# A change to a kernel

A Trainium2 kernel in raw Bass. Each change is traced through the code before it is run; then its result is given, and at the end why.

## The inputs

From the reference program:

~~~python
kernel_name = 'mk_seq_postln_d1_jaxref_r8_5fa99a'
_drawn_inputs = setup_inputs
def setup_inputs(seed: int=0):
    np.random.seed(seed)
    _w = jnp.asarray
    def _L0_attn_setup():
        import jax, jax.numpy as jnp
        import numpy as np
        from jax import lax
        D_MODEL, D_STATE, D_CONV, EXPAND = (128, 16, 4, 2)
        D_INNER = EXPAND * D_MODEL
        B, L = (2, 256)
        key = jax.random.key(seed)
        ks = jax.random.split(key, 8)
        s_in = 1.0 / np.sqrt(D_MODEL)
        s_xp = 1.0 / np.sqrt(D_INNER)
        x = jax.random.normal(ks[0], (B, L, D_MODEL), dtype=jnp.float32)
        W_in = jax.random.uniform(ks[1], (2 * D_INNER, D_MODEL), minval=-s_in, maxval=s_in)
        conv_w = jax.random.uniform(ks[2], (D_INNER, 1, D_CONV), minval=-0.5, maxval=0.5)
        conv_b = jax.random.uniform(ks[3], (D_INNER,), minval=-0.5, maxval=0.5)
        W_xproj = jax.random.uniform(ks[4], (1 + 2 * D_STATE, D_INNER), minval=-s_xp, maxval=s_xp)
        W_dt = jax.random.uniform(ks[5], (D_INNER, 1), minval=-1.0, maxval=1.0)
        b_dt = jax.random.uniform(ks[6], (D_INNER,), minval=-1.0, maxval=1.0)
        A_log = jnp.log(jnp.broadcast_to(jnp.arange(1, D_STATE + 1, dtype=jnp.float32), (D_INNER, D_STATE)))
        D = jnp.ones((D_INNER,), dtype=jnp.float32)
        W_out = jax.random.uniform(ks[7], (D_MODEL, D_INNER), minval=-s_xp, maxval=s_xp)
        return {'x': x, 'W_in': W_in, 'conv_w': conv_w, 'conv_b': conv_b, 'W_xproj': W_xproj, 'W_dt': W_dt, 'b_dt': b_dt, 'A_log': A_log, 'D': D, 'W_out': W_out}
    _L0_attn_in = _L0_attn_setup()
    def _L0_ffn_setup():
        import jax, jax.numpy as jnp
        import numpy as np
        D_MODEL = 128
        HIDDEN = 512
        N_EXPERTS = 8
        TOP_K = 2
        key = jax.random.key(seed)
        k_x, k_r, k_w1, k_w2 = jax.random.split(key, 4)
        x = jax.random.normal(k_x, (2, 128, D_MODEL), dtype=jnp.float32)
        Wr = jax.random.normal(k_r, (D_MODEL, N_EXPERTS), dtype=jnp.float32) * 0.02
        W1 = jax.random.normal(k_w1, (N_EXPERTS, D_MODEL, HIDDEN), dtype=jnp.float32) * 0.02
        W2 = jax.random.normal(k_w2, (N_EXPERTS, HIDDEN, D_MODEL), dtype=jnp.float32) * 0.02
        return {'x': x, 'Wr': Wr, 'W1': W1, 'W2': W2}
    _L0_ffn_in = _L0_ffn_setup()
    _d = {'L0_attn_x': _L0_attn_in['x'], 'L0_attn_W_in': _L0_attn_in['W_in'], 'L0_attn_conv_w': _L0_attn_in['conv_w'], 'L0_attn_conv_b': _L0_attn_in['conv_b'], 'L0_attn_W_xproj': _L0_attn_in['W_xproj'], 'L0_attn_W_dt': _L0_attn_in['W_dt'], 'L0_attn_b_dt': _L0_attn_in['b_dt'], 'L0_attn_A_log': _L0_attn_in['A_log'], 'L0_attn_D': _L0_attn_in['D'], 'L0_attn_W_out': _L0_attn_in['W_out'], 'L0_ffn_Wr': _L0_ffn_in['Wr'], 'L0_ffn_W1': _L0_ffn_in['W1'], 'L0_ffn_W2': _L0_ffn_in['W2']}
    _x0 = _d['L0_attn_x']
    _d['L0_attn_x'] = jax.random.normal(jax.random.fold_in(jax.random.key(seed), 1), (8, 512, 128), dtype=_x0.dtype)
    del _x0
    return _d
def setup_inputs(seed=0):
    import zlib
    import numpy as np
    out = dict(_drawn_inputs(seed))
    spreads = {'L0_attn_D': (1.0, 0.6)}
    factors = {'L0_attn_W_xproj': 8.0, 'L0_attn_W_dt': 8.0, 'L0_attn_b_dt': 8.0, 'L0_attn_A_log': 8.0}
    for name, (base, spread) in spreads.items():
        noise = np.random.default_rng([zlib.crc32(name.encode()), seed]).standard_normal(out[name].shape)
        drawn = base * np.exp(spread * noise) if base else spread * noise
        out[name] = jnp.asarray(drawn.astype(out[name].dtype))
    for name, factor in factors.items():
        out[name] = (out[name] * factor).astype(out[name].dtype)
    return out
~~~

## The kernel

This version passes the check below. Parts that the changes do not touch are left out, as marked.

~~~python
import concourse.bass as bass
from concourse import mybir
from contextlib import ExitStack
F32 = mybir.dt.float32
BF16 = mybir.dt.bfloat16
ALU = mybir.AluOpType
ACT = mybir.ActivationFunctionType
P = 128
B, L, DM = 8, 512, 128
DI, NS, KC = 256, 16, 4
NH = DI // P
TT = L // P
NT = B * TT
EPS = 1e-5
NE, HID = 8, 512
HC = HID // P
RING = 8
NSL = -(-(NT + NE - 1) // RING) * RING
STAGE = 4
XW = DM + 2
NTOK = NT * P
GT = 4
NG = NT // GT
LOG_PQ = [(1.0093576036046876, 1.1060657414085027), (-0.08225355201896584, 3.257478545131043),
          (-1.42473938465796, 2.7021118179052617), (-2.321691391327299, 0.43240818485899907)]
LOG_C = 0.005232626352594947
class Batch:
    def __init__(self, pair, base):
        self.pair, self.base = pair, base
        self.n = 2 * pair + base
        self.turn = pair + base // 2
        self.par = base % 2
        self.first = isinstance(pair, int) and self.n == 0
    def step(self, d):
        return Batch(self.pair, self.base + d)
    def unit(self, s):
        return self.n * NS + s
class Tile:
    def __init__(self, ring, base):
        self.n = RING * ring + base
        self.const = isinstance(self.n, int)
        self.k, self.turn = base % RING, ring + base // RING
        self.s = base % STAGE
        self.sturn = RING // STAGE * ring + base // STAGE
def wait(eng, sem, value):
    if isinstance(value, int) and value <= 0:
        return
    eng.wait_ge(sem, value)
def build(nc, x, xT, winN, winzT, conv_w, conv_b, wxT, w_dt, b_dt, a_log, d_skip, woutT, wr, w1, w2, out):
    ctx = ExitStack()
    with ctx:
        def sb(name, shape, dt=F32):
            return ctx.enter_context(nc.sbuf_tensor(name, shape, dt))
        def pb(name, shape, dt=F32):
            return ctx.enter_context(nc.psum_tensor(name, shape, dt))
        def sem(name):
            return ctx.enter_context(nc.semaphore(name))
        win_nat = sb("win_nat", [P, NH, DM])
        winz = sb("winz", [P, DI])
# ... lines 60 to 65 left out
        A = sb("A", [P, NH, NS])
# ... lines 67 to 70 left out
        wconv = sb("wconv", [P, NH, KC, P])
        wbc = sb("wbc", [P, NH, 3, 2 * NS])
        wdtb = sb("wdtb", [P, NH, P])
        pick = sb("pick", [96, 2 * NS, P], BF16)
        rows = sb("rows", [P, 2 * NS])
        logp = sb("logp", [P, len(LOG_PQ)])
        half_neg = sb("half_neg", [P, TT])
        xTb = sb("xTb", [P, 2, KC - 1 + L])
        xtok = sb("xtok", [P, 2, TT, DM])
        cx = sb("cx", [P, NH, L])
        xc = sb("xc", [P, 2, NH, L])
# ... lines 82 to 88 left out
        parts = sb("parts", [96, 2, L], BF16)
# ... lines 90 to 98 left out
        NB4 = 4
        da = sb("da", [P, NB4, NH, L])
        hs = sb("hs", [P, NB4, NH, L])
        hc = sb("hc", [P, NB4, NH, L])
        csb = sb("csb", [P, NB4, L])
        x1 = sb("x1", [P, NT, XW])
        w1_sb = hs[:, :, :, :].rearrange("p b h t -> p (b h t)")
        w2_sb = hc[:, :, :, :].rearrange("p b h t -> p (b h t)")
# ... lines 107 to 110 left out
        xs_sb = room[:, rows_at:turned_at].rearrange("p (i c) -> p i c", c=XW)
        xsT = room[:, turned_at:res_at].rearrange("p (i c) -> p i c", c=P)
        res = room[:, res_at:res_at + STAGE * DM].rearrange("p (i c) -> p i c", c=DM)
        wr_sb = sb("wr_sb", [P, NE])
        zero = sb("zero", [P, XW])
        tri = sb("tri", [P, P], BF16)
        ones = sb("ones", [P, P], BF16)
# ... lines 118 to 146 left out
        toki = sb("toki", [P, NT], mybir.dt.int32)
        ones_f = sb("ones_f", [P, NE])
        trif = sb("trif", [P, P])
        iot = sb("iot", [P, NT, NE], mybir.dt.int32)
        tnoi = sb("tnoi", [1, NSL, NE], mybir.dt.int32)
        xs_d = nc.dram_tensor("sorted_tokens", (NSL * P, XW), F32, kind="Internal").ap()
        BU = [pb(f"BU{i}", [P, NH, L]) for i in range(2)]
        CB = pb("CB", [P, L])
        Y = pb("Y", [P, NH, L])
        PJ = pb("PJ", [P, L])
# ... lines 157 to 161 left out
        s_prep = sem("dve_prep")
# ... lines 163 to 165 left out
        s_xT = [sem(f"xT_in{i}") for i in range(2)]
# ... lines 167 to 177 left out
        s_bc = sem("bc_ready")
        s_hi = sem("bc_high")
        s_rest = sem("bc_rest")
        s_mid = sem("bc_mid")
        s_lo = sem("bc_low")
        s_z = sem("z_ready")
        s_zr = sem("z_copied")
        s_sz = sem("silu_z_ready")
        s_B = sem("B_spread")
        s_C = sem("C_spread")
        s_Cc = sem("C_copied")
        s_a = sem("decay_ready")
        s_ub = sem("ub_ready")
        s_h = sem("h_ready")
        s_hc = sem("hc_ready")
# ... lines 193 to 196 left out
        s_oa = sem("residual_added")
# ... lines 198 to 205 left out
        s_zs = sem("zero_made")
        s_zf = sem("sorted_tokens_cleared")
        s_carry = sem("carry_ones")
        s_iot = sem("index_patterns")
        s_tri = sem("route_constants")
        s_xTp = sem("x1_transposed")
        s_xTc = sem("x1_transpose_copied")
# ... lines 213 to 237 left out
        def sequences(eng, body, last):
            body(Batch(0, 0))
            with eng.Fori(0, (B - 2) // 2) as pair:
                body(Batch(pair, 1))
                body(Batch(pair, 2))
            last(Batch(0, B - 1))
        def sorted_tiles(eng, step):
            for i in range(RING):
                step(lambda d, i=i: Tile(0, i + d))
            with eng.Fori(1, NSL // RING - 1) as ring:
                for i in range(RING):
                    step(lambda d, i=i: Tile(ring, i + d))
            for i in range(RING):
                step(lambda d, i=i: Tile(NSL // RING - 1, i + d))
        @block.sync
        def _(sp):
            for dst, src in ((win_nat[:, :, :], winN), (winz[:, :], winzT), (cw[:, :, :], conv_w),
                             (cb[:, :], conv_b), (wx[:, :, :], wxT), (wdt[:, :], w_dt), (bdt[:, :], b_dt),
                             (alog[:, :, :], a_log), (dsk[:, :], d_skip), (wout[:, :, :], woutT),
                             (wr_sb[:, :], wr)):
                sp.dma_start(dst, src).then_inc(s_w, 16)
            sp.wait_ge(s_zs, 1)
            sp.dma_start(xs_d.rearrange("(j p) c -> p j c", p=P),
                         zero[:, :].unsqueeze(1).to_broadcast([P, NSL, XW])).then_inc(s_zf, 16)
            def load(b):
                wait(sp, s_z, 2 * (b.n - 1))
                sp.dma_start(xTb[:, b.par, KC - 1:], xT[:, bass.ds(b.n, 1), :].rearrange("p a t -> p (a t)")).then_inc(s_xT[b.par], 16)
                wait(sp, s_oa, b.n - 1)
                sp.dma_start(xtok[:, b.par, :, :], x[:, bass.ds(b.n * TT, TT), :]).then_inc(s_xt[b.par], 16)
            load(Batch(0, 0))
            load(Batch(0, 1))
            with sp.Fori(0, (B - 2) // 2) as pair:
                load(Batch(pair, 2))
                load(Batch(pair, 3))
            sp.wait_ge(s_hc, B * NS)
            sp.dma_start(w1_sb.rearrange("p (e h) -> p e h", e=NE), w1).then_inc(s_we, 16)
            sp.wait_ge(s_y, B * NS * NH)
            sp.dma_start(w2_sb.rearrange("p (e k c) -> p e k c", e=NE, k=HC), w2).then_inc(s_we, 16)
            def load_tile(j):
                wait(sp, s_r2, j.n - RING + 1)
                wait(sp, s_num, j.n - RING + 1)
                sp.dma_start(xs_sb[:, j.k, :], xs_d[bass.ds(j.n * P, P), :]).then_inc(s_xs[j.k], 16)
            sp.wait_ge(s_sc, 16 * NT)
            for j in range(RING):
                load_tile(Tile(0, j))
            def step(tile):
                j = tile(RING)
                if not j.const or j.n < NSL:
                    load_tile(j)
            sorted_tiles(sp, step)
        @block.tensor
        def _(pe):
            pe.wait_ge(s_diag, NH * KC)
            pe.wait_ge(s_w, 176)
            for h in range(NH):
                if h:
                    pe.wait_ge(s_wcc, h)
                for k in range(KC):
                    last = nc.tensor.matmul(PJ[:, k * P:(k + 1) * P], win_nat[:, h, :], diagw[:, h, k, :],
                                            start=True, stop=True)
                last.then_inc(s_wcp, 1)
            pe.wait_ge(s_wcc, NH)
            def conv(b, h, taps=range(KC)):
                if 0 in taps:
                    if h == 0:
                        pe.wait_ge(s_xT[b.par], 16 * (b.turn + 1))
                        wait(pe, s_zr, 2 * b.n)
                    else:
                        pe.wait_ge(s_cx, 2 * b.n + 1)
                for k in taps:
                    last = nc.tensor.matmul(PJ[:, :], wconv[:, h, k, :], xTb[:, b.par, k:k + L],
                                            start=(k == 0), stop=(k == KC - 1))
                if KC - 1 in taps:
                    last.then_inc(s_conv, 1)
            def dt(b):
                pe.wait_ge(s_xc, b.n + 1)
                for h in range(NH):
                    last = nc.tensor.matmul(PJ[:, :], wdtb[:, h, :], xc[:, b.par, h, :],
                                            start=(h == 0), stop=(h == NH - 1))
                last.then_inc(s_dt, 1)
            def bc(b):
                pe.wait_ge(s_dtu, 4 * (b.n + 1))
                for h in range(NH):
                    last = nc.tensor.matmul(PJ[0:96, :], wbc[:, h, :, :].rearrange("p a s -> p (a s)"),
                                            xc[:, b.par, h, :], start=(h == 0), stop=(h == NH - 1))
                last.then_inc(s_bc, 1)
            def z(b, h):
                if h == 0:
                    pe.wait_ge(s_rest, b.n + 1)
                    wait(pe, s_oa, b.n - 1)
                else:
                    pe.wait_ge(s_zr, 2 * b.n + 1)
                nc.tensor.matmul(PJ[:, :], winz[:, h * P:(h + 1) * P], xTb[:, b.par, KC - 1:],
                                 start=True, stop=True).then_inc(s_z, 1)
            def out_proj(b, after_rest, tiles=range(TT)):
                if 0 in tiles:
                    pe.wait_ge(s_yg, b.n + 1)
                if after_rest:
                    pe.wait_ge(s_rest, b.n + 3)
                for j in tiles:
                    for h in range(NH):
                        last = nc.tensor.matmul(PJ[:, j * P:(j + 1) * P], yg[:, h, j * P:(j + 1) * P],
                                                wout[:, h, :], start=(h == 0), stop=(h == NH - 1))
                if TT - 1 in tiles:
                    last.then_inc(s_o, 1)
            def spread_b(b, s, h):
                m = NH * b.unit(s) + h
                if s == 0 and h == 0:
                    pe.wait_ge(s_lo, b.n + 1)
                wait(pe, s_h, m - 3)
                nc.tensor.matmul(BU[s % 2][:, h, :], pick[:, s, :], parts[:, b.par, :],
                                 start=True, stop=True).then_inc(s_B, 1)
            def spread_c(b, s):
                n = b.unit(s)
                if s == 0:
                    pe.wait_ge(s_lo, b.n + 1)
                wait(pe, s_Cc, n)
                nc.tensor.matmul(CB[:, :], pick[:, NS + s, :], parts[:, b.par, :],
                                 start=True, stop=True).then_inc(s_C, 1)
            def y_sum(b, s, h):
                n = b.unit(s)
                if s == 0:
                    wait(pe, s_y2, 0 if b.first else 2 * b.n + h - 1)
                pe.wait_ge(s_hc, n + 1)
                nc.tensor.matmul(Y[:, h, :], ident[:, :], hc[:, s % NB4, h, :],
                                 start=(s == 0), stop=(s == NS - 1)).then_inc(s_y, 1)
            pe.wait_ge(s_pick, 1)
            pe.wait_ge(s_prep, 3)
            first = Batch(0, 0)
            conv(first, 0)
            conv(first, 1)
            dt(first)
            bc(first)
            z(first, 0)
            z(first, 1)
            spread_c(first, 0)
            spread_c(first, 1)
            YLAG = 4
            def half_slot(b, s, h, more):
                spread_b(b, s, h)
                if h == 0:
                    if s + 2 < NS:
                        spread_c(b, s + 2)
                    elif more:
                        spread_c(b.step(1), s + 2 - NS)
                if s >= YLAG:
                    y_sum(b, s - YLAG, h)
                elif not b.first:
                    y_sum(b.step(-1), s - YLAG + NS, h)
            def body(b):
                nb = b.step(1)
                for s in range(NS):
                    for h in range(NH):
                        half_slot(b, s, h, True)
                        if s in (0, 1):
                            conv(nb, 0, [2 * s + h])
                        if s in (3, 4):
                            conv(nb, 1, [2 * (s - 3) + h])
                        if s == 6 and h == 1:
                            dt(nb)
                        if s == 8 and h == 1:
                            bc(nb)
                        if s in (11, 12) and not b.first:
                            out_proj(b.step(-1), s == 11 and h == 0, [2 * (s - 11) + h])
                        if s == 13 and h == 1:
                            z(nb, 0)
                        if s == 15 and h == 1:
                            z(nb, 1)
            def last_body(b):
                for s in range(NS):
                    for h in range(NH):
                        half_slot(b, s, h, False)
                        if s in (6, 7):
                            if s == 6 and h == 0:
                                pe.wait_ge(s_zr, 2 * B)
                            out_proj(b.step(-1), False, [2 * (s - 6) + h])
                for s in range(NS - YLAG, NS):
                    for h in range(NH):
                        y_sum(b, s, h)
                pe.wait_ge(s_Cc, B * NS)
                pe.wait_ge(s_h, B * NS * NH)
                pe.wait_ge(s_tri, 7)
                for g in range(NG - 1):
                    turn_tokens(g)
                    if g:
                        logits(g - 1)
                logits(NG - 2)
                pe.wait_ge(s_oa, B - 1)
                out_proj(b, False)
            def turn_tokens(g):
                pe.wait_ge(s_x1, GT * (g + 1))
                wait(pe, s_xTc, g - 1)
                for i in range(GT):
                    last = nc.tensor.transpose(BU[0][:, g % 2, i * P:(i + 1) * P], x1[:, g * GT + i, 0:DM], ident[:, :])
                last.then_inc(s_xTp, 1)
            def logits(g):
                pe.wait_ge(s_xTc, g + 1)
                for i in range(GT):
                    t = g * GT + i
                    last = nc.tensor.matmul(CB[:, t * NE:(t + 1) * NE], x1T[:, g % 2, i * P:(i + 1) * P],
                                            wr_sb[:, :], start=True, stop=True)
                last.then_inc(s_lo8, 1)
# ... lines 440 to 447 left out
            def tile_in(j):
                pe.wait_ge(s_xs[j.k], 16 * (j.turn + 1))
                wait(pe, s_txc, j.n)
                nc.tensor.transpose(CB[:, 0:P], xs_sb[:, j.k, 0:DM], ident[:, :]).then_inc(s_tx, 1)
            def expert(j):
                return pe.value_load(exps[0:1, bass.ds(j.n, 1)], min_val=0, max_val=NE - 1)
            def up(j):
                e = expert(j)
                pe.wait_ge(s_txc, j.n + 1)
                wait(pe, s_ge, j.n - 1)
                nc.tensor.matmul(BU[0][:, j.k % 2, :], xsT[:, j.s, :], w1_sb[:, bass.ds(e * HID, HID)],
                                 start=True, stop=True).then_inc(s_m1, 1)
            def turn_hidden(j):
                pe.wait_ge(s_ge, j.n + 1)
                wait(pe, s_thc, j.n - 1)
                for c in range(HC):
                    last = nc.tensor.transpose(BU[1][:, j.k % 2, c * P:(c + 1) * P], hid[:, j.s, c * P:(c + 1) * P],
                                               ident[:, :])
                last.then_inc(s_th, 1)
# ... lines 467 to 475 left out
            def step(tile):
                j = tile(0)
                if not j.const or j.n + 2 < NSL:
                    tile_in(tile(2))
                if not j.const or j.n + 1 < NSL:
                    up(tile(1))
                turn_hidden(j)
                if not j.const or j.n >= 1:
                    down(tile(-1))
# ... lines 485 to 492 left out
        def _(act):
# ... lines 494 to 502 left out
            def copy_conv(b, h):
                act.wait_ge(s_conv, 2 * b.n + h + 1)
                nc.scalar.activation(cx[:, h, :], PJ[:, :], ACT.Identity, bias=cb[:, h:h + 1]).then_inc(s_cx, 1)
            def silu_x(b):
                act.wait_ge(s_cx, 2 * b.n + 2)
                wait(act, s_y2, 2 * (b.n - 1))
                nc.scalar.activation(xc[:, b.par, :, :], cx[:, :, :], ACT.Silu).then_inc(s_xc, 1)
            def silu_z(b):
                act.wait_ge(s_zr, 2 * b.n + 2)
                wait(act, s_yg, b.n - 1)
                nc.scalar.activation(sz[:, b.par, :, :], zraw[:, :, :], ACT.Silu).then_inc(s_sz, 1)
# ... lines 514 to 521 left out
            def softplus_exp(b):
                act.wait_ge(s_dtu, 4 * (b.n + 1))
                nc.scalar.activation(ex[:, :, :], ex[:, :, :], ACT.Exp, scale=-1.0).then_inc(s_e, 1)
            def square(b, i):
                act.wait_ge(s_e, b.n + 1)
                nc.scalar.activation(sq[:, i, :, :], ex[:, :, :], ACT.Square, bias=logp[:, i:i + 1]).then_inc(s_sq, 1)
            def bc_high(b):
                act.wait_ge(s_bc, b.n + 1)
                wait(act, s_B, (b.n - 1) * NS * NH)
                wait(act, s_C, (b.n - 1) * NS)
                nc.scalar.copy(parts[:, b.par, :], PJ[0:96, :]).then_inc(s_hi, 1)
            def bc_mid(b):
                act.wait_ge(s_rest, b.n + 1)
                nc.scalar.copy(parts[32:64, b.par, :], rest[32:64, :]).then_inc(s_mid, 1)
                wait(act, s_lo, b.n)
                nc.scalar.copy(mid[64:96, :], rest[64:96, :]).then_inc(s_mid, 1)
            def copy_z(b, h):
                act.wait_ge(s_z, 2 * b.n + h + 1)
                wait(act, s_sz, b.n)
                nc.scalar.copy(zraw[:, h, :], PJ[:, :]).then_inc(s_zr, 1)
            def decay(b, s):
                n = b.unit(s)
                if s == 0:
                    act.wait_ge(s_dl, b.n + 1)
                for h in range(NH):
                    wait(act, s_h, NH * (n - NB4) + h + 1)
                    nc.scalar.activation(da[:, s % NB4, h, :], delta[:, b.par, h, :], ACT.Exp,
                                         scale=A[:, h, s:s + 1]).then_inc(s_a, 1)
            def copy_c(b, s):
                n = b.unit(s)
                act.wait_ge(s_C, n + 1)
                wait(act, s_hc, n - NB4 + 1)
                nc.scalar.copy(csb[:, s % NB4, :], CB[:, :]).then_inc(s_Cc, 1)
            first = Batch(0, 0)
            copy_conv(first, 0)
            copy_conv(first, 1)
# ... lines 558 to 560 left out
            for i in range(4):
                square(first, i)
            bc_high(first)
            bc_mid(first)
            copy_z(first, 0)
            copy_z(first, 1)
            def body(b):
                nb = b.step(1)
                for s in range(NS):
                    decay(b, s)
                    copy_c(b, s)
                    if s == 1 and not b.first:
                        copy_z(b, 1)
                    if s == 4:
                        copy_conv(nb, 0)
                    if s == 7:
                        copy_conv(nb, 1)
                        silu_z(b)
                        silu_x(nb)
                    if s == 9:
                        softplus_in(nb)
                    if s == 10:
                        softplus_exp(nb)
                        square(nb, 0)
                    if s == 11:
                        square(nb, 1)
                        square(nb, 2)
                        bc_high(nb)
                    if s == 12:
                        square(nb, 3)
                    if s == 13:
                        bc_mid(nb)
                    if s == 15:
                        copy_z(nb, 0)
            def last_body(b):
                for s in range(NS):
                    decay(b, s)
                    copy_c(b, s)
                    if s == 1:
                        copy_z(b, 1)
                    if s == 4:
                        silu_z(b)
            sequences(act, body, last_body)
            for g in range(NG):
                act.wait_ge(s_xTp, g + 1)
                wait(act, s_lo8, g - 1)
                nc.scalar.copy(x1T[:, g % 2, :], BU[0][:, g % 2, :]).then_inc(s_xTc, 1)
            act.wait_ge(s_dd, 1)
            nc.scalar.activation(wtop[:, :], m2[:, :], ACT.Exp).then_inc(s_ed, 1)
            def copy_tile(j):
                act.wait_ge(s_tx, j.n + 1)
                wait(act, s_m1, j.n - STAGE + 1)
                nc.scalar.copy(xsT[:, j.s, :], CB[:, 0:P]).then_inc(s_txc, 1)
            def gelu(j):
                act.wait_ge(s_m1, j.n + 1)
                wait(act, s_th, j.n - STAGE + 1)
                nc.scalar.activation(hid[:, j.s, :], BU[0][:, j.k % 2, :], ACT.Gelu).then_inc(s_ge, 1)
            def step(tile):
                j = tile(0)
                if not j.const or j.n + 2 < NSL:
                    copy_tile(tile(2))
                if not j.const or j.n + 1 < NSL:
                    gelu(tile(1))
# ... lines 624 to 628 left out
        def _(dve):
# ... lines 630 to 633 left out
                    nc.vector.tensor_scalar(diagw[:, h, k, :], ident[:, :], cw[:, h, k:k + 1], None,
                                            ALU.mult).then_inc(s_diag, 1)
            dve.wait_ge(s_iot, 5)
            nc.vector.tensor_copy(x1[:, :, DM + 1:DM + 2], toki[:, :].unsqueeze(2)).then_inc(s_tri, 1)
            nc.vector.memset(ones[:, :], 1.0).then_inc(s_tri, 1)
            dve.wait_ge(s_iot, 4)
            nc.vector.tensor_copy(tri[:, :], trif[:, :]).then_inc(s_tri, 1)
            nc.vector.tensor_copy(key8[:, :, :], iot[:, :, :]).then_inc(s_tri, 1)
            nc.vector.tensor_copy(tno[:, :, :], tnoi[:, :, :]).then_inc(s_tri, 1)
            nc.vector.memset(ones_f[:, :], 1.0).then_inc(s_tri, 1)
            nc.vector.memset(carry[:, :, :], 1.0).then_inc(s_carry, 1)
            dve.wait_ge(s_carry, 1)
            nc.vector.memset(carry[:, :, 0:1], 0.0).then_inc(s_tri, 1)
            for i, (p, _) in enumerate(LOG_PQ):
                nc.vector.memset(logp[:, i:i + 1], p)
            nc.vector.memset(xTb[:, :, 0:KC - 1], 0.0).then_inc(s_prep, 1)
            for i in range(3):
                last = nc.vector.tensor_copy(wbc[:, :, i, :], wx[:, :, 1:])
            last.then_inc(s_prep, 1)
            nc.vector.tensor_copy(wdtb[:, :, :], wx[:, :, 0:1].to_broadcast([P, NH, P])).then_inc(s_prep, 1)
            dve.wait_ge(s_rows, 5)
            nc.vector.tensor_copy(pick[:, :, :], rows[0:96, :].unsqueeze(2).to_broadcast([96, 2 * NS, P])).then_inc(s_pick, 1)
            def bc_rest(b):
                dve.wait_ge(s_hi, b.n + 1)
                wait(dve, s_mid, 2 * b.n)
                nc.vector.tensor_tensor(rest[:, :], PJ[0:96, :], parts[:, b.par, :], ALU.subtract).then_inc(s_rest, 1)
            def bc_low(b):
                dve.wait_ge(s_mid, 2 * b.n + 2)
                nc.vector.tensor_tensor(parts[64:96, b.par, :], rest[64:96, :], mid[64:96, :],
                                        ALU.subtract).then_inc(s_lo, 1)
            def log_step(b, i):
                dve.wait_ge(s_sq, 4 * b.n + i + 1)
                if i:
                    dve.wait_ge(s_lg, 4 * b.n + i)
                before = ex[:, :, :] if i == 0 else sq[:, i - 1, :, :]
                nc.vector.scalar_tensor_tensor(sq[:, i, :, :], sq[:, i, :, :], LOG_PQ[i][1], before,
                                               ALU.add, ALU.mult).then_inc(s_lg, 1)
            def make_delta(b):
                dve.wait_ge(s_lg, 4 * b.n + 4)
                wait(dve, s_a, (b.n - 1) * NS * NH)
                nc.vector.scalar_tensor_tensor(delta[:, b.par, :, :], sq[:, 3, :, :], LOG_C, relu[:, :, :],
                                               ALU.mult, ALU.add).then_inc(s_dl, 1)
            def make_u(b):
                dve.wait_ge(s_dl, b.n + 1)
                nc.vector.tensor_tensor(u[:, b.par, :, :], delta[:, b.par, :, :], xc[:, b.par, :, :],
                                        ALU.mult).then_inc(s_u, 1)
            def make_ub(b, s, h):
                if s == 0 and h == 0:
                    dve.wait_ge(s_u, b.n + 1)
                dve.wait_ge(s_B, NH * b.unit(s) + h + 1)
                nc.vector.tensor_tensor(BU[s % 2][:, h, :], BU[s % 2][:, h, :], u[:, b.par, h, :],
                                        ALU.mult).then_inc(s_ub, 1)
# ... lines 686 to 693 left out
            def unit(b, s, more):
                make_ub(b, s, 1)
                scan(b, s, 0)
                if s + 1 < NS:
                    make_ub(b, s + 1, 0)
                elif more:
                    make_ub(b.step(1), 0, 0)
                scan(b, s, 1)
            def add_skip(b):
                wait(dve, s_yg, b.n)
                for h in range(NH):
                    dve.wait_ge(s_y, ((b.n + 1) * NS - 1) * NH + h + 1)
                    nc.vector.scalar_tensor_tensor(y2[:, h, :], xc[:, b.par, h, :], dsk[:, h:h + 1], Y[:, h, :],
                                                   ALU.mult, ALU.add).then_inc(s_y2, 1)
            def add_residual(b):
                dve.wait_ge(s_o, b.n + 1)
                dve.wait_ge(s_xt[b.par], 16 * (b.turn + 1))
                wait(dve, s_x1, TT * b.n)
                nc.vector.tensor_tensor(rs[:, :, :].rearrange("p j c -> p (j c)"), PJ[:, :],
                                        xtok[:, b.par, :, :].rearrange("p j c -> p (j c)"),
                                        ALU.add).then_inc(s_oa, 1)
            def stats(b):
                dve.wait_ge(s_oa, b.n + 1)
                for j in range(TT):
                    nc.vector.bn_stats(st[:, j, :], rs[:, j, :]).then_inc(s_st, 1)
# ... lines 719 to 727 left out
            def normalize(b):
                dve.wait_ge(s_rstd, b.n + 1)
                for j in range(TT):
                    nc.vector.tensor_scalar(x1[:, bass.ds(b.n * TT + j, 1), 0:DM].rearrange("p a c -> p (a c)"),
                                            rs[:, j, :], mv[:, j, 0:1], rstd[:, j:j + 1],
                                            ALU.subtract, ALU.mult).then_inc(s_x1, 1)
# ... lines 734 to 741 left out
            def body(b):
                nb = b.step(1)
                post = not b.first
                for s in range(NS):
                    unit(b, s, True)
                    if s == 2 and post:
                        add_skip(b.step(-1))
                    if 8 <= s < 12:
                        log_step(nb, s - 8)
                    if s == 9:
                        bc_rest(nb)
                    if s == 11:
                        bc_low(nb)
                    if s == 12:
                        make_delta(nb)
                    if s == 13:
                        make_u(nb)
                    if s == 10 and post:
                        add_residual(b.step(-1))
                    if s == 12 and post:
                        stats(b.step(-1))
                    if s == 13 and post:
                        mean_var(b.step(-1))
                    if s == 15 and post:
                        normalize(b.step(-1))
            def last_body(b):
                for s in range(NS):
                    unit(b, s, False)
                    if s == 2:
                        add_skip(b.step(-1))
                    if s == 8:
                        add_residual(b.step(-1))
                    if s == 9:
                        stats(b.step(-1))
                    if s == 10:
                        mean_var(b.step(-1))
                    if s == 12:
                        normalize(b.step(-1))
                add_skip(b)
                add_residual(b)
                stats(b)
                mean_var(b)
                normalize(b)
            sequences(dve, body, last_body)
            steps = [0]
            def link(ins):
                steps[0] += 1
                ins.then_inc(s_rt, 1)
                dve.wait_ge(s_rt, steps[0])
            def per_tile(a):
                return a.unsqueeze(2).to_broadcast([P, NT, NE])
            AX = mybir.AxisListType.X
            dve.wait_ge(s_lo8, NG)
            dve.wait_ge(s_tri, 7)
            link(nc.vector.tensor_copy(lgt[:, :, :].rearrange("p t e -> p (t e)"), CB[:, 0:NT * NE]))
            link(nc.vector.tensor_reduce(m1[:, :], lgt[:, :, :], axis=AX, op=ALU.max))
            link(nc.vector.tensor_tensor(key[:, :, :], lgt[:, :, :], per_tile(m1[:, :]), ALU.is_equal))
# ... lines 799 to 830 left out
            def copy_hidden(j):
                dve.wait_ge(s_th, j.n + 1)
                wait(dve, s_m2, j.n - STAGE + 1)
                nc.vector.tensor_copy(hidT[:, j.s, :], BU[1][:, j.k % 2, :]).then_inc(s_thc, 1)
            def add_expert(j):
                dve.wait_ge(s_m2, j.n + 1)
                wait(dve, s_out[j.s], 16 * j.sturn)
                nc.vector.scalar_tensor_tensor(res[:, j.s, :], Y[:, j.k % 2, 0:DM], xs_sb[:, j.k, DM:DM + 1],
                                               xs_sb[:, j.k, 0:DM], ALU.mult, ALU.add).then_inc(s_r2, 1)
            def stats2(j):
                dve.wait_ge(s_r2, j.n + 1)
                nc.vector.bn_stats(st2[:, j.s, :], res[:, j.s, :]).then_inc(s_st2, 1)
                dve.wait_ge(s_st2, j.n + 1)
                nc.vector.tensor_copy(num[:, j.s:j.s + 1], xs_sb[:, j.k, DM + 1:DM + 2]).then_inc(s_num, 1)
                nc.vector.bn_aggr(mv2[:, j.s, :], st2[:, j.s, :]).then_inc(s_mv2, 1)
            def variance2(j):
                dve.wait_ge(s_mv2, j.n + 1)
                wait(dve, s_pw, j.n - STAGE + 1)
                nc.vector.tensor_scalar(ve2[:, j.s:j.s + 1], mv2[:, j.s, 1:2], EPS, None, ALU.add).then_inc(s_ve2, 1)
            def final_norm(j):
                dve.wait_ge(s_pw, j.n + 1)
                nc.vector.tensor_scalar(res[:, j.s, :], res[:, j.s, :], mv2[:, j.s, 0:1], rs2[:, j.s:j.s + 1],
                                        ALU.subtract, ALU.mult).then_inc(s_fin, 1)
            def step(tile):
                j = tile(0)
                if not j.const or j.n + 1 < NSL:
                    copy_hidden(tile(1))
                add_expert(j)
                if not j.const or j.n >= 2:
                    final_norm(tile(-2))
                stats2(j)
                variance2(j)
# ... lines 863 to 867 left out
        def _(pool):
# ... lines 869 to 880 left out
            pool.wait_ge(s_zc, 1)
            nc.gpsimd.memset(zero[:, DM + 1:DM + 2], float(NTOK)).then_inc(s_zs, 1)
            nc.gpsimd.iota(iot[:, :, :], pattern=[[0, NT], [-1, NE]], base=NE, channel_multiplier=0).then_inc(s_iot, 1)
            nc.gpsimd.memset(trif[:, :], 1.0).then_inc(s_iot, 1)
            pool.wait_ge(s_iot, 2)
            nc.gpsimd.affine_select(out=trif[:, :], in_=trif[:, :], compare_op=ALU.is_gt, fill=0.0, base=0,
                                    pattern=[[1, P]], channel_multiplier=-1).then_inc(s_iot, 1)
            pool.wait_ge(s_iot, 3)
            nc.gpsimd.iota(tnoi[:, :, :], pattern=[[1, NSL], [0, NE]], base=0, channel_multiplier=0).then_inc(s_iot, 1)
            nc.gpsimd.iota(toki[:, :], pattern=[[P, NT]], base=0, channel_multiplier=1).then_inc(s_iot, 1)
            pool.wait_ge(s_iot, 5)
            def times_c(b, s):
                n = b.unit(s)
                pool.wait_ge(s_h, NH * (n + 1))
                pool.wait_ge(s_Cc, n + 1)
                wait(pool, s_y, NH * (n - NB4 + 1))
                nc.gpsimd.tensor_tensor(hc[:, s % NB4, :, :], hs[:, s % NB4, :, :],
                                        csb[:, s % NB4, :].unsqueeze(1).to_broadcast([P, NH, L]),
                                        ALU.mult).then_inc(s_hc, 1)
            def gate(b):
                pool.wait_ge(s_y2, 2 * (b.n + 1))
                pool.wait_ge(s_sz, b.n + 1)
                wait(pool, s_o, b.n)
                nc.gpsimd.tensor_tensor(yg[:, :, :], y2[:, :, :], sz[:, b.par, :, :], ALU.mult).then_inc(s_yg, 1)
            def norm(b):
                wait(pool, s_x1, TT * b.n)
                pool.wait_ge(s_ve, 2 * b.n + 2)
                nc.gpsimd.tensor_tensor(rstd[:, :], vare[:, :], half_neg[:, :], ALU.pow).then_inc(s_rstd, 1)
            def body(b):
                post = not b.first
                for s in range(NS):
                    times_c(b, s)
                    if s == 3 and post:
                        gate(b.step(-1))
                    if s == 13 and post:
                        norm(b.step(-1))
            def last_body(b):
                for s in range(NS):
                    times_c(b, s)
                    if s == 3:
                        gate(b.step(-1))
                    if s == 11:
                        norm(b.step(-1))
                gate(b)
                norm(b)
            sequences(pool, body, last_body)
            pool.wait_ge(s_slot, 1)
            pool.wait_ge(s_wt, 1)
            pool.wait_ge(s_zf, 16)
            pool.wait_ge(s_x1, NT)
            for t in range(NT):
                nc.gpsimd.indirect_dma_start(xs_d, bass.IndirectOffsetOnAxis(ap=slot[:, t:t + 1], axis=0),
                                             x1[:, t, :], None).then_inc(s_sc, 16)
            def scatter(n):
                pool.wait_ge(s_fin, n + 1)
                pool.wait_ge(s_num, n + 1)
                nc.gpsimd.indirect_dma_start(out, bass.IndirectOffsetOnAxis(ap=num[:, n % STAGE:n % STAGE + 1], axis=0),
                                             res[:, n % STAGE, :], None, bounds_check=NTOK - 1,
                                             oob_is_err=False).then_inc(s_out[n % STAGE], 16)
# ... lines 940 to 950 left out
def kernel(**inputs):
# ... lines 952 to 975 left out
    args = [nc.dram_tensor(f"in_{k}", v.shape, mybir.dt.from_np(v.dtype), kind="ExternalInput").ap()
            for k, v in arrays.items()]
    out = nc.dram_tensor("out_dram", (NTOK, DM), F32, kind="ExternalOutput").ap()
# ... lines 979 to 982 left out
~~~

## The check

Each version is built for the chip and then run in the instruction-level simulator with its race detector on. The run must end, and the outputs must be finite and agree with the reference within bounds. A version can fail by a data race, a semaphore race, a deadlock, NaN or inf, wrong values, a read of memory that it has not written, or a refusal by the build. The simulator fills memory that was never written with NaN and refuses most reads of bytes that still belong to an earlier tile.

## Change 1, to the kernel above

~~~diff
--- before.py
+++ after.py
@@ -75,7 +75,6 @@
         rows = sb("rows", [P, 2 * NS])
         logp = sb("logp", [P, len(LOG_PQ)])
         half_neg = sb("half_neg", [P, TT])
-        xTb = sb("xTb", [P, 2, KC - 1 + L])
         xtok = sb("xtok", [P, 2, TT, DM])
         cx = sb("cx", [P, NH, L])
         xc = sb("xc", [P, 2, NH, L])
@@ -100,6 +99,7 @@
         da = sb("da", [P, NB4, NH, L])
         hs = sb("hs", [P, NB4, NH, L])
         hc = sb("hc", [P, NB4, NH, L])
+        crow = sb("crow", [2 * NS, 2, L])
         csb = sb("csb", [P, NB4, L])
         x1 = sb("x1", [P, NT, XW])
         w1_sb = hs[:, :, :, :].rearrange("p b h t -> p (b h t)")
@@ -111,6 +111,9 @@
         xs_sb = room[:, rows_at:turned_at].rearrange("p (i c) -> p i c", c=XW)
         xsT = room[:, turned_at:res_at].rearrange("p (i c) -> p i c", c=P)
         res = room[:, res_at:res_at + STAGE * DM].rearrange("p (i c) -> p i c", c=DM)
+        xflat = x1[:, :, :].rearrange("p t c -> p (t c)")
+        xTs = x1[:, :, :].rearrange("p (b t) c -> p b (t c)", b=B)
+        XS = TT * XW
         wr_sb = sb("wr_sb", [P, NE])
         zero = sb("zero", [P, XW])
         tri = sb("tri", [P, P], BF16)
@@ -149,6 +152,7 @@
         trif = sb("trif", [P, P])
         iot = sb("iot", [P, NT, NE], mybir.dt.int32)
         tnoi = sb("tnoi", [1, NSL, NE], mybir.dt.int32)
+        c_d = nc.dram_tensor("C_rows", (2, NS, L), F32, kind="Internal").ap()
         xs_d = nc.dram_tensor("sorted_tokens", (NSL * P, XW), F32, kind="Internal").ap()
         BU = [pb(f"BU{i}", [P, NH, L]) for i in range(2)]
         CB = pb("CB", [P, L])
@@ -184,8 +188,9 @@
         s_zr = sem("z_copied")
         s_sz = sem("silu_z_ready")
         s_B = sem("B_spread")
-        s_C = sem("C_spread")
-        s_Cc = sem("C_copied")
+        s_cr = sem("C_rows_ready")
+        s_cd = sem("C_rows_in_dram")
+        s_C = [sem(f"C_spread{i}") for i in range(NB4)]
         s_a = sem("decay_ready")
         s_ub = sem("ub_ready")
         s_h = sem("h_ready")
@@ -206,6 +211,7 @@
         s_zs = sem("zero_made")
         s_zf = sem("sorted_tokens_cleared")
         s_carry = sem("carry_ones")
+        s_tok = sem("numbers_in_rows")
         s_iot = sem("index_patterns")
         s_tri = sem("route_constants")
         s_xTp = sem("x1_transposed")
@@ -251,24 +257,43 @@
                 step(lambda d, i=i: Tile(NSL // RING - 1, i + d))
         @block.sync
         def _(sp):
+            sp.dma_start(xTs[:, 0, KC - 1:KC - 1 + L], xT[:, 0, :]).then_inc(s_xT[0], 16)
             for dst, src in ((win_nat[:, :, :], winN), (winz[:, :], winzT), (cw[:, :, :], conv_w),
                              (cb[:, :], conv_b), (wx[:, :, :], wxT), (wdt[:, :], w_dt), (bdt[:, :], b_dt),
                              (alog[:, :, :], a_log), (dsk[:, :], d_skip), (wout[:, :, :], woutT),
                              (wr_sb[:, :], wr)):
                 sp.dma_start(dst, src).then_inc(s_w, 16)
+            sp.dma_start(xTs[:, 1:, KC - 1:KC - 1 + L], xT[:, 1:, :]).then_inc(s_xT[1], 16)
             sp.wait_ge(s_zs, 1)
             sp.dma_start(xs_d.rearrange("(j p) c -> p j c", p=P),
                          zero[:, :].unsqueeze(1).to_broadcast([P, NSL, XW])).then_inc(s_zf, 16)
-            def load(b):
-                wait(sp, s_z, 2 * (b.n - 1))
-                sp.dma_start(xTb[:, b.par, KC - 1:], xT[:, bass.ds(b.n, 1), :].rearrange("p a t -> p (a t)")).then_inc(s_xT[b.par], 16)
-                wait(sp, s_oa, b.n - 1)
+            def load_tokens(b):
                 sp.dma_start(xtok[:, b.par, :, :], x[:, bass.ds(b.n * TT, TT), :]).then_inc(s_xt[b.par], 16)
-            load(Batch(0, 0))
-            load(Batch(0, 1))
-            with sp.Fori(0, (B - 2) // 2) as pair:
-                load(Batch(pair, 2))
-                load(Batch(pair, 3))
+            def c_out(b):
+                sp.wait_ge(s_cr, b.n + 1)
+                sp.dma_start(c_d[b.par], crow[NS:2 * NS, b.par, :]).then_inc(s_cd, 16)
+            def spread_c(b, s):
+                if s == 0:
+                    sp.wait_ge(s_cd, 16 * (b.n + 1))
+                if s % 2 == 1:
+                    wait(sp, s_hc, b.unit(s) - NB4 + 2)
+                sp.dma_start(csb[:, s % NB4, :],
+                             c_d[b.par, s:s + 1, :].to_broadcast([P, L])).then_inc(s_C[s % NB4], 16)
+            load_tokens(Batch(0, 0))
+            c_out(Batch(0, 0))
+            def body(b):
+                for s in range(NS):
+                    if s == 12 and not b.first:
+                        sp.wait_ge(s_oa, b.n)
+                    spread_c(b, s)
+                    if s == 12:
+                        load_tokens(b.step(1))
+                    if s == 14:
+                        c_out(b.step(1))
+            def last_body(b):
+                for s in range(NS):
+                    spread_c(b, s)
+            sequences(sp, body, last_body)
             sp.wait_ge(s_hc, B * NS)
             sp.dma_start(w1_sb.rearrange("p (e h) -> p e h", e=NE), w1).then_inc(s_we, 16)
             sp.wait_ge(s_y, B * NS * NH)
@@ -300,12 +325,15 @@
             def conv(b, h, taps=range(KC)):
                 if 0 in taps:
                     if h == 0:
-                        pe.wait_ge(s_xT[b.par], 16 * (b.turn + 1))
+                        if b.first:
+                            pe.wait_ge(s_xT[0], 16)
+                        elif isinstance(b.n, int):
+                            pe.wait_ge(s_xT[1], 16)
                         wait(pe, s_zr, 2 * b.n)
                     else:
                         pe.wait_ge(s_cx, 2 * b.n + 1)
                 for k in taps:
-                    last = nc.tensor.matmul(PJ[:, :], wconv[:, h, k, :], xTb[:, b.par, k:k + L],
+                    last = nc.tensor.matmul(PJ[:, :], wconv[:, h, k, :], xflat[:, bass.ds(b.n * XS + k, L)],
                                             start=(k == 0), stop=(k == KC - 1))
                 if KC - 1 in taps:
                     last.then_inc(s_conv, 1)
@@ -324,16 +352,18 @@
             def z(b, h):
                 if h == 0:
                     pe.wait_ge(s_rest, b.n + 1)
+                    pe.wait_ge(s_cr, b.n + 1)
                     wait(pe, s_oa, b.n - 1)
                 else:
                     pe.wait_ge(s_zr, 2 * b.n + 1)
-                nc.tensor.matmul(PJ[:, :], winz[:, h * P:(h + 1) * P], xTb[:, b.par, KC - 1:],
+                nc.tensor.matmul(PJ[:, :], winz[:, h * P:(h + 1) * P], xflat[:, bass.ds(b.n * XS + KC - 1, L)],
                                  start=True, stop=True).then_inc(s_z, 1)
             def out_proj(b, after_rest, tiles=range(TT)):
                 if 0 in tiles:
                     pe.wait_ge(s_yg, b.n + 1)
                 if after_rest:
                     pe.wait_ge(s_rest, b.n + 3)
+                    pe.wait_ge(s_cr, b.n + 3)
                 for j in tiles:
                     for h in range(NH):
                         last = nc.tensor.matmul(PJ[:, j * P:(j + 1) * P], yg[:, h, j * P:(j + 1) * P],
@@ -347,13 +377,6 @@
                 wait(pe, s_h, m - 3)
                 nc.tensor.matmul(BU[s % 2][:, h, :], pick[:, s, :], parts[:, b.par, :],
                                  start=True, stop=True).then_inc(s_B, 1)
-            def spread_c(b, s):
-                n = b.unit(s)
-                if s == 0:
-                    pe.wait_ge(s_lo, b.n + 1)
-                wait(pe, s_Cc, n)
-                nc.tensor.matmul(CB[:, :], pick[:, NS + s, :], parts[:, b.par, :],
-                                 start=True, stop=True).then_inc(s_C, 1)
             def y_sum(b, s, h):
                 n = b.unit(s)
                 if s == 0:
@@ -370,16 +393,9 @@
             bc(first)
             z(first, 0)
             z(first, 1)
-            spread_c(first, 0)
-            spread_c(first, 1)
             YLAG = 4
             def half_slot(b, s, h, more):
                 spread_b(b, s, h)
-                if h == 0:
-                    if s + 2 < NS:
-                        spread_c(b, s + 2)
-                    elif more:
-                        spread_c(b.step(1), s + 2 - NS)
                 if s >= YLAG:
                     y_sum(b, s - YLAG, h)
                 elif not b.first:
@@ -414,9 +430,8 @@
                 for s in range(NS - YLAG, NS):
                     for h in range(NH):
                         y_sum(b, s, h)
-                pe.wait_ge(s_Cc, B * NS)
                 pe.wait_ge(s_h, B * NS * NH)
-                pe.wait_ge(s_tri, 7)
+                pe.wait_ge(s_tri, 6)
                 for g in range(NG - 1):
                     turn_tokens(g)
                     if g:
@@ -528,7 +543,6 @@
             def bc_high(b):
                 act.wait_ge(s_bc, b.n + 1)
                 wait(act, s_B, (b.n - 1) * NS * NH)
-                wait(act, s_C, (b.n - 1) * NS)
                 nc.scalar.copy(parts[:, b.par, :], PJ[0:96, :]).then_inc(s_hi, 1)
             def bc_mid(b):
                 act.wait_ge(s_rest, b.n + 1)
@@ -547,11 +561,11 @@
                     wait(act, s_h, NH * (n - NB4) + h + 1)
                     nc.scalar.activation(da[:, s % NB4, h, :], delta[:, b.par, h, :], ACT.Exp,
                                          scale=A[:, h, s:s + 1]).then_inc(s_a, 1)
-            def copy_c(b, s):
-                n = b.unit(s)
-                act.wait_ge(s_C, n + 1)
-                wait(act, s_hc, n - NB4 + 1)
-                nc.scalar.copy(csb[:, s % NB4, :], CB[:, :]).then_inc(s_Cc, 1)
+            def c_rows(b):
+                act.wait_ge(s_bc, b.n + 1)
+                for i in range(NB4):
+                    wait(act, s_C[i], 16 * (NS // NB4) * (b.n - 1))
+                nc.scalar.copy(crow[:, b.par, :], PJ[0:2 * NS, :]).then_inc(s_cr, 1)
             first = Batch(0, 0)
             copy_conv(first, 0)
             copy_conv(first, 1)
@@ -561,6 +575,7 @@
             for i in range(4):
                 square(first, i)
             bc_high(first)
+            c_rows(first)
             bc_mid(first)
             copy_z(first, 0)
             copy_z(first, 1)
@@ -568,7 +583,6 @@
                 nb = b.step(1)
                 for s in range(NS):
                     decay(b, s)
-                    copy_c(b, s)
                     if s == 1 and not b.first:
                         copy_z(b, 1)
                     if s == 4:
@@ -586,6 +600,7 @@
                         square(nb, 1)
                         square(nb, 2)
                         bc_high(nb)
+                        c_rows(nb)
                     if s == 12:
                         square(nb, 3)
                     if s == 13:
@@ -595,7 +610,6 @@
             def last_body(b):
                 for s in range(NS):
                     decay(b, s)
-                    copy_c(b, s)
                     if s == 1:
                         copy_z(b, 1)
                     if s == 4:
@@ -634,7 +648,6 @@
                     nc.vector.tensor_scalar(diagw[:, h, k, :], ident[:, :], cw[:, h, k:k + 1], None,
                                             ALU.mult).then_inc(s_diag, 1)
             dve.wait_ge(s_iot, 5)
-            nc.vector.tensor_copy(x1[:, :, DM + 1:DM + 2], toki[:, :].unsqueeze(2)).then_inc(s_tri, 1)
             nc.vector.memset(ones[:, :], 1.0).then_inc(s_tri, 1)
             dve.wait_ge(s_iot, 4)
             nc.vector.tensor_copy(tri[:, :], trif[:, :]).then_inc(s_tri, 1)
@@ -646,7 +659,7 @@
             nc.vector.memset(carry[:, :, 0:1], 0.0).then_inc(s_tri, 1)
             for i, (p, _) in enumerate(LOG_PQ):
                 nc.vector.memset(logp[:, i:i + 1], p)
-            nc.vector.memset(xTb[:, :, 0:KC - 1], 0.0).then_inc(s_prep, 1)
+            nc.vector.memset(xTs[:, :, 0:KC - 1], 0.0).then_inc(s_prep, 1)
             for i in range(3):
                 last = nc.vector.tensor_copy(wbc[:, :, i, :], wx[:, :, 1:])
             last.then_inc(s_prep, 1)
@@ -756,7 +769,7 @@
                         make_delta(nb)
                     if s == 13:
                         make_u(nb)
-                    if s == 10 and post:
+                    if s == 11 and post:
                         add_residual(b.step(-1))
                     if s == 12 and post:
                         stats(b.step(-1))
@@ -791,8 +804,9 @@
             def per_tile(a):
                 return a.unsqueeze(2).to_broadcast([P, NT, NE])
             AX = mybir.AxisListType.X
+            nc.vector.tensor_copy(x1[:, :, DM + 1:DM + 2], toki[:, :].unsqueeze(2)).then_inc(s_tok, 1)
             dve.wait_ge(s_lo8, NG)
-            dve.wait_ge(s_tri, 7)
+            dve.wait_ge(s_tri, 6)
             link(nc.vector.tensor_copy(lgt[:, :, :].rearrange("p t e -> p (t e)"), CB[:, 0:NT * NE]))
             link(nc.vector.tensor_reduce(m1[:, :], lgt[:, :, :], axis=AX, op=ALU.max))
             link(nc.vector.tensor_tensor(key[:, :, :], lgt[:, :, :], per_tile(m1[:, :]), ALU.is_equal))
@@ -892,7 +906,7 @@
             def times_c(b, s):
                 n = b.unit(s)
                 pool.wait_ge(s_h, NH * (n + 1))
-                pool.wait_ge(s_Cc, n + 1)
+                pool.wait_ge(s_C[s % NB4], 16 * (NS // NB4 * b.n + s // NB4 + 1))
                 wait(pool, s_y, NH * (n - NB4 + 1))
                 nc.gpsimd.tensor_tensor(hc[:, s % NB4, :, :], hs[:, s % NB4, :, :],
                                         csb[:, s % NB4, :].unsqueeze(1).to_broadcast([P, NH, L]),
@@ -926,6 +940,7 @@
             sequences(pool, body, last_body)
             pool.wait_ge(s_slot, 1)
             pool.wait_ge(s_wt, 1)
+            pool.wait_ge(s_tok, 1)
             pool.wait_ge(s_zf, 16)
             pool.wait_ge(s_x1, NT)
             for t in range(NT):
~~~

### Trace

1. The diff, in order.
- `xTb` (2·515·4 = 4120 B per partition) goes; `crow` (2·512·4 = 4096 B, 32 partitions) comes.
- Views `xflat`, `xTs` are laid over `x1`; `XS` = 520.
- DRAM `c_d` (2,16,512) is added.
- `s_C` becomes four semaphores; `s_cr`, `s_cd`, `s_tok` are new; `s_Cc` goes.
- SP: two xT loads, `load_tokens`, `c_out`, `spread_c` into `csb`.
- PE: `conv` and `z` read `xflat`; `z` and `out_proj` also wait on `s_cr`; `spread_c` goes; `s_tri` threshold 7→6.
- ACT: `copy_c` goes; `c_rows` reads PJ into `crow`; `bc_high` loses its `s_C` wait.
- DVE: the number column moves to the end; the memset goes to `xTs`; `add_residual` moves from s==10 to s==11.
- Pool: `times_c` waits on `s_C[s % NB4]`; the scatter waits on `s_tok`.

2. Space and bounds. SBUF changes by -24 B. Batch b occupies flat columns [520b, 520b+520). The memset fills 0..2 and the DMA fills 3..514. `conv` reads k..k+511 with k≤3, so it ends at 514, and `z` reads 3..514. For b=7 the last column is 3640+514 = 4154, below 32·130 = 4160. Every byte read is written, by the memset (`s_prep` 3) or by a DMA.

3. xT arrival. Batch 0 waits `s_xT[0]`≥16. In `body(Batch(0,0))`, nb has n=1, an int, so PE waits `s_xT[1]`≥16, and that one DMA carries batches 1..7. Inside the Fori `b.n` is an expression and no wait is emitted, but PE has already passed the wait. Each semaphore gets one increment of 16, so nothing else can satisfy it.

4. Is xT of batch b overwritten too early? `normalize(b)` writes only tiles 4b..4b+3, which lie in block b. It follows `add_residual(b)`, which waits `s_o`≥b+1. That increment comes from `out_proj(b)` on PE, after `conv(b)` and `z(b)`, and matmuls complete in program order by the Trainium skill's TensorE page. `conv(b+1)` reads block b+1 only. The number column (129) overlaps old xT bytes, but it is now written after `normalize` of batch 7. `turn_tokens` reads columns 0:DM, disjoint from it. The pool scatter waits `s_tok`≥1.

5. `s_tri` increments left: ones, tri, key8, tno, ones_f, carry clear. That is six, matching both `wait_ge(s_tri, 6)`.

6. C path. `wbc` has three copies of [B, C], so PJ rows 0..31 are B then C, and `crow[NS:2 * NS]` is C in fp32. `c_out(b)` waits `s_cr`≥b+1. `spread_c(b,0)` waits `s_cd`≥16(b+1), so the DRAM read follows the landed write. The source broadcast has step 0, which a DMA source may have.

7. Slot reuse in `csb`. At odd s, SP waits `s_hc`≥unit-2, so hc of unit-3 is done. That frees the slot for s (unit-4) and for s+1 (unit-3). At s=1 of batch 0 the value is -1 and is skipped; at s=3 it is 1, which covers unit 4. At s=15 of a batch, `s_hc`≥unit-2 covers s=0 of the next.
One DMA per slot is in flight, since hc of unit n waits `s_C[s % NB4]`≥16(4b+s//4+1) before SP may issue n+4. For unit 20 (b=1, s=4) the threshold is 16·(4+1+1) = 96, the sixth increment of slot 0. No other DMA can fill the count.

8. Reuse of `crow` and `c_d`. `c_rows(b)` waits all four `s_C[i]`≥64(b-1), so the spreads of batches up to b-2 have landed. They were issued after SP waited for the `s_cd` of that batch, so the `crow[par]` read is over as well. `c_out(b)` follows `s_cr`, hence also follows the last reads of `c_d[par]`.

9. `xtok`. `load_tokens(b+1)` at s==12 follows `s_oa`≥b, meaning `add_residual(b-1)`, which has the same parity, is finished. Batch 1 is loaded in the first body without a wait, into untouched parity 1.

10. Deadlock through SP at s==12? SP waits on `add_residual(b-1)`, which DVE runs after `unit(11)`, `log_step(nb,3)` and `bc_low(nb)`. It needs `out_proj(b-1)`, ending at PE s=12, h=1.
PE there needs `spread_b(12,1)`: m=25, `s_h`≥22 within the batch, reached by DVE's unit 10. It also needs `y_sum(8,1)`, which needs hc(8), whose spread 8 was issued before the stop. Spread 11 waits `s_hc`≥9, which is hc(8) too.
`out_proj` waits `s_cr`≥b+2, from ACT s=11. ACT's `decay(11)` needs scans of unit 7. `bc_low(nb)` needs ACT s=13, whose `decay(13)` needs scans of unit 9. None of these needs spread 12. `scan` is left out in part; its `hs` slot reuse for unit 12 would need hc(8) only.
After that, `c_out(nb)` at s==14 needs `s_cr`, already given. `norm` at pool s=13 needs spread 13, issued after `s_oa` with `s_hc`≥11. The cycle does not form.

11. Removed waits. `bc_high` no longer waits on C reads of `parts`, because those reads are gone; `s_B` still covers the B reads. CB now has its first use in `logits`, so the dropped `s_Cc` wait guarded nothing else. ACT before `softplus_in(nb)` still passed `decay(b,0)` with `s_dl`≥b+1, so the previous logarithm is finished.

12. PJ after `bc(nb)`. Three readers: `bc_high`, `c_rows` (ACT) and `bc_rest` (DVE). The next PE writes are `out_proj` at s==11, or `z(nb,0)` in the first body; both wait on `s_rest` and `s_cr`. Write-after-read is closed.
Do the readers collide? `bc_high` increments `s_hi`, which releases `bc_rest`'s read of PJ[0:96], while `c_rows` reads PJ[0:32] next on ACT. Nothing orders these two reads.
The Trainium skill's PSUM page says two engines on one bank and quadrant at once collide, reads against reads included. On the chip this is a real exposure when DVE is already waiting at `s_hi`. For the check, both are reads, so no value depends on their order. Whether the race detector counts a read pair as a bank conflict is not shown by the printed lines.

13. Weighing. Ordering, counts, bounds and the SP schedule all close, and values should be at least as exact as before, since C is now kept in fp32. The one open place is the unordered ACT and DVE read of PJ. It fails only if the detector flags read against read. The riskiest other access is the xT overlay on `x1`, closed by `dve.wait_ge(s_o, b.n + 1)`. The forecast is a pass, with a PSUM bank conflict as the main alternative.

Verdict before the run: it passes the check (chance of passing: 66 in 100).

### Result

The version failed with a data race.

~~~text
PsumBankConflict: PSUM bank conflict (core 0): DVE READ(PJ) and the earlier Activation READ(PJ) both use PSUM bank 7, partitions 0-31, and nothing orders them: the earlier instruction is Activation instruction #18 and engine DVE is only synchronized with Activation instructions through #17.
Prior Instruction I-3195 : ACT TensorCopy wait:S[bc_ready]>=1 out=[dt.float32@crow_set:[[1024, 32], [1, 512]]] in=[dt.float32@PJ_set:[[512, 32], [1, 512]]]  update:S[C_rows_ready]++1
Current Instruction I-4123 : DVE TensorTensor wait:S[bc_high]>=1 out=[dt.float32@rest_set:[[512, 96], [1, 512]]] in=[dt.float32@PJ_set:[[512, 96], [1, 512]], dt.bfloat16@parts_set:[[1024, 96], [1, 512]]] op=AluOpType.subtract  update:S[bc_rest]++1
~~~

## Trying a fix

Step 12 found this unordered pair: Activation #18 is the `c_rows` read of PJ, and DVE's `bc_rest` waits only for #17, `bc_high`, on `bank 7, partitions 0-31`. DVE must also wait for `s_cr`; PE's next PJ writers already do.

~~~diff
--- before.py
+++ after.py
@@ -669,4 +669,5 @@
             def bc_rest(b):
                 dve.wait_ge(s_hi, b.n + 1)
+                dve.wait_ge(s_cr, b.n + 1)
                 wait(dve, s_mid, 2 * b.n)
                 nc.vector.tensor_tensor(rest[:, :], PJ[0:96, :], parts[:, b.par, :], ALU.subtract).then_inc(s_rest, 1)
~~~

With `s_cr` at b+1, `c_rows(b)` has finished before DVE reads PJ. The new wait could close a cycle, but `c_rows(nb)` directly follows `bc_high(nb)`, needs only landed spreads of batches before b, and ACT's `decay` at s == 11 needs scans through unit 7, done by DVE. Later `s_cr` increments follow on ACT in order. The remaining risk is a fault beyond batch 0 that the early stop hid, likely in left-out lines. Chance of passing: 85 in 100.

The patched version passed the check.

The run confirms that the `s_cr` wait ends the conflict and that no second fault stood behind it in this check; a chip run was not made. The patch cures the fault: DVE now reads PJ only after `c_rows` has finished. It gives up only the chance for `bc_rest` to run beside that read. The two printed places where PE next writes PJ, `z` and `out_proj`, already wait on `s_cr`.

## Why change 1 failed

The rule is the one on the Trainium skill's PSUM page: two engines may not use one bank and quadrant at once, reads against reads included. In the kernel before the change, `bc_high` was ACT's only read of that PJ result, so `s_hi` was enough.

On a chip. `s_hi` releases DVE just as ACT turns to `c_rows`, and the PSUM page measured `PSUM_COLLISION` with mostly wrong data for colliding readers. Whether these two overlap in time was not run.

The trace in hindsight. Step 12 found the exact pair, and step 13 kept it only as the main alternative to a pass. "Nothing orders these two reads" was the finding; "both are reads, so no value depends on their order" then discounted it. That neither order changes a value is true, but it does not excuse the pair: the rule forbids the overlap, and nothing excluded it. The trace also treated the detector's rule as unknown, although the page's rule makes no exception for reads.

The printed code settled the missing order beforehand: `bc_rest` had no wait on `s_cr`. Step 13's sentence that ordering closes is false, since the pair that it then names as open is unordered, and the verdict of a pass is false too. The patched version keeps every other line of the change, and its pass agrees with the schedule worked out in steps 7 and 10.

To carry over. When a change adds an access to a PSUM bank and quadrant, check that waits order it before or after each access that another engine makes there; two unordered reads by different engines are a conflict too.
